# A change to a kernel

A Trainium2 kernel in raw Bass. Each change is traced through the code before it is run; then its result is given, and at the end why.

## The inputs

From the reference program:

~~~python
kernel_name = 'mk_seq_preln_d1_jaxref_r8_5134b7'
~~~

The reference program's inputs, by name, type and shape:

~~~text
L0_attn_x: float32 [4, 1024, 128]
L0_attn_time_decay: float32 [128]
L0_attn_time_mix_k: float32 [1, 1, 128]
L0_attn_time_mix_v: float32 [1, 1, 128]
L0_attn_time_mix_r: float32 [1, 1, 128]
L0_attn_Wk: float32 [128, 128]
L0_attn_Wv: float32 [128, 128]
L0_attn_Wr: float32 [128, 128]
L0_attn_Wo: float32 [128, 128]
L0_attn_ln_g: float32 [128]
L0_attn_ln_b: float32 [128]
L0_ffn_ew: float32 [6, 3]
L0_ffn_act_w: float32 [6]
L0_ffn_We: float32 [20, 128, 128]
L0_ffn_be: float32 [20, 128]
L0_ffn_Wq: float32 [6, 128, 128]
L0_ffn_Wk: float32 [6, 128, 128]
L0_ffn_Wv: float32 [6, 128, 128]
L0_ffn_Wo: float32 [6, 128, 128]
L0_ffn_ln_g: float32 [128]
L0_ffn_ln_b: float32 [128]
~~~

## The kernel

This version passes the check below. Parts that the changes do not touch are left out, as marked.

~~~python
from contextlib import ExitStack
# ... lines 2 to 8 stand in the diff
P = 128
BANK = 512
NODES = 6
MAX_PREV = 5
H = 8
VW = 32
# ... lines 15 to 22 stand in the diff
def ascending_runs(slots):
    runs = []
    for i, part in enumerate(slots):
        if runs and part == runs[-1][1] + runs[-1][2]:
            runs[-1][2] += 1
# ... lines 28 to 30 left out
def node_sources(c):
    first = sum(min(i + 1, MAX_PREV) for i in range(c))
    n = min(c + 1, MAX_PREV)
    return (first + n - 1, first, first + n // 2), (c - n, c - n + n // 2)
def build(nc, x, time_decay, mix_k, mix_v, mix_r, Wk, Wv, Wr, Wo, ln_g, ln_b, ew, act_w, We, be,
          fWq, fWk, fWv, fWo, fln_g, fln_b, out):
    B, S, D = x.shape
    DH = D // H
    NCH = S // P
    NHALF = S // BANK
    CPB = BANK // P
    NR = HG * CPB
    UNITS = NODES * B
    GPU = (H // HG) * NHALF
    UC = GPU * NCH
# ... lines 46 to 52 stand in the diff
    LAST_STEP = STEPS + 2 * NCH
    ctx = ExitStack()
    with ctx:
        def sb(name, shape, dt=F32):
            return ctx.enter_context(nc.sbuf_tensor(name, shape, dt))
        def dram(name, shape, dt=F32):
            return nc.dram_tensor(name, shape, dt, kind="Internal").ap()
        def sem(name):
            return ctx.enter_context(nc.semaphore(name))
        def sems(names):
# ... lines 63 to 81 stand in the diff
        den_pack = sb("den_pack", [P, H * S // P])
        rden_pack = sb("rden_pack", [P, H * S // P])
        w_edge_q = sb("w_edge_q", [P, NODES, D])
        w_q = sb("w_q", [P, NODES, D])
        w_o = sb("w_o", [P, NODES, D])
        w_k_fold = sb("w_k_fold", [P, NODES, D])
        w_v_fold = sb("w_v_fold", [P, NODES, D])
        v_bias = sb("v_bias", [P, NODES, D])
        col = sb("col", [P, 64])
        ident = sb("ident", [P, P])
        carried_col = sb("carried_col", [P, B, 2])
        out_g = sb("out_g", [P, D])
# ... lines 94 to 102 stand in the diff
        rstd = sb("rstd", [P, 2 * B + 1, CPB])
        neg_half = sb("neg_half", [P, CPB])
        mixing = sb("mixing", [P, 6, BANK])
        mixing_xT = sb("mixing_xT", [P, BANK + 1])
        w_time_t = sb("w_time_t", [P, 7, D])
        bank = [ctx.enter_context(nc.psum_tensor(f"bank{i}", [P, BANK], F32)) for i in range(8)]
        ST_BANKS, MAX_BANKS, CTX_BANK, MISC = (0, 1, 2), (3, 4, 5), 6, 7
        p_wt, p_we, p_be, p_fold, p_mt, p_mk, p_mv, p_mr, p_mo, p_mt2 = sems(
            "p_wt p_we p_be p_fold p_mt p_mk p_mv p_mr p_mo p_mt2")
        p_st, p_mx, p_ctx, p_q, p_kh, p_qh, p_v, p_o, p_ft, p_last = sems(
# ... lines 113 to 139 stand in the diff
        raw_wq = we_t[:, 18:18 + NODES, :]
        DMA = 16
        TIME_LOADS = 4 + 1 + 3 + 2
# ... lines 143 to 156 stand in the diff
                      raw[:, :, :].rearrange("p u s -> p (u s)")[:, 0:BANK + 1], own_xT, own_xT, own_xT, own_xT]
        EARLY = 4
        x_nat = [node_ring[:, b, 1, :] for b in range(B)]
        last_y, last_x2, last_den = (mixing_f[:, k * S:(k + 1) * S] for k in range(3))
        td = col[:, C_TD:C_TD + 1].to_broadcast([P, BANK])
        def half_of(hf):
            return slice(hf * BANK, (hf + 1) * BANK)
# ... lines 164 to 167 left out
        MIX_STAGES = 18
        EARLY_AT = ((0, 0), (1, 2), (2, 6), (3, 8))
        WEIGHTS_AT, UNIT0_AT = 8, 2 + MIX_STAGES
        FOLDS_AT = UNIT0_AT + 3 - NODES
        TURNS = 8 + MIX_STAGES + 1
        LATE_AT = ((4, -13), (5, 6), (6, 25), (7, 44))
        def late_stages(s):
            return [(i, s - at) for i, at in LATE_AT if 0 <= s - at < MIX_STAGES]
        def early_stages(t):
# ... lines 177 to 182 stand in the diff
            turns = [0]
            def any_bank():
                turns[0] += 1
                return turns[0] % 4
            def free_bank(i):
                if i in freed:
                    e.wait_ge(*freed[i])
                return bank[i]
            def turn_four(i, srcs, signal):
# ... lines 192 to 194 left out
                done.then_inc(signal, 1)
            def mix(i, k, pick):
# ... lines 197 to 203 left out
                if k in (PROJ_K, PROJ_V, PROJ_R):
# ... lines 205 to 209 left out
                    e.matmul(bk[:, :], w_time_t[:, 2 * n + 1, :], xT[:, 0:BANK], start=False, stop=True).then_inc(
                        (p_mk, p_mv, p_mr)[n], 1)
                    freed[at] = ((a_ek, v_ekv, a_er)[n], i + 1)
                if k == OUT:
# ... lines 214 to 217 left out
                    else:
                        e.wait_ge(g_gate, i + 1 - EARLY)
# ... lines 220 to 310 left out
            def stages(s, half):
                u, r = divmod(s, UC)
                nxt, prev = u + 1, u - 1
# ... lines 314 to 337 left out
            e.wait_ge(d_time, DMA * TIME_LOADS)
# ... lines 339 to 346 left out
            for t in range(TURNS):
# ... lines 348 to 350 left out
                if 0 <= w < 3:
                    if w == 0:
                        e.wait_ge(d_weights, DMA * WEIGHT_LOADS)
# ... lines 354 to 366 left out
                if z == 0:
                    e.wait_ge(a_fold, 1)
# ... lines 369 to 377 left out
            e.wait_ge(a_fold, NODES)
            ring = 0
            for s in range(-LOOKAHEAD, LAST_STEP):
                for j in range(HG):
                    n = HG * s + j
                    if 0 <= s < STEPS:
                        G, chunk = divmod(s, NCH)
                        u, g = divmod(G, GPU)
                        hg, qh = divmod(g, NHALF)
                        h = hg * HG + j
                        i = ST_BANKS[n % 3]
                        if n >= 3:
                            e.wait_ge(a_exp, n - 2)
# ... lines 391 to 409 stand in the diff
                            e.wait_ge(v_mx, ring - 2)
                        elif i in freed:
# ... lines 412 to 419 stand in the diff
                        G = (s + LOOKAHEAD - 1) // NCH
                        if j == 3 and s % NCH == 2 and 0 <= G < GROUPS:
                            i = MAX_BANKS[ring % 3]
                            e.wait_ge(v_mx, ring - 2)
                            e.wait_ge(v_cmb, G + 1)
                            e.transpose(bank[i][0:NR, 0:P], max_col[:, G % 2, :], ident[:, :]).then_inc(p_mx, 1)
                            ring += 1
                z = s - 1
                if 0 <= z < STEPS:
                    G, chunk = divmod(z, NCH)
                    u, g = divmod(G, GPU)
                    hg = g // NHALF
                    e.wait_ge(a_exp, HG * z + HG)
                    if chunk == 0:
# ... lines 434 to 437 left out
                        if G > 0:
                            e.wait_ge(a_cv, G)
# ... lines 440 to 443 left out
        def scalar_program(e):
            def mix(i, k):
# ... lines 446 to 452 left out
                if k == PROJ_K:
                    e.wait_ge(p_mk, i + 1)
                    e.activation(ek, bank[where["k", i]][:, :], ACT.Exp).then_inc(a_ek, 1)
                if k == PROJ_R:
                    e.wait_ge(p_mr, i + 1)
                    e.activation(er, bank[where["r", i]][:, :], ACT.Exp, scale=-1.0).then_inc(a_er, 1)
                if k == DEN and i < EARLY:
                    e.wait_ge(a_er, i + 1)
                    e.activation(er, er, ACT.Copy, bias=1.0).then_inc(a_r1, 1)
                if k == TURN2:
                    e.wait_ge(p_mt2, i + 1)
                    e.activation(node_ring[:, i // 2, 0, half_of(i % 2)], bank[where["turn2", i]][:, :],
                                 ACT.Copy).then_inc(a_node, 1)
            def replicate_bias(c):
# ... lines 467 to 469 left out
                e.activation(we_t[:, 12 + c, :], be_cols[:, ev:ev + 1].to_broadcast([P, P]), ACT.Copy).then_inc(a_rep, 1)
            def fold(c):
# ... lines 472 to 474 left out
                if c == 0:
                    e.wait_ge(d_weights, DMA * WEIGHT_LOADS)
# ... lines 477 to 483 left out
                e.activation(col[:, C_BK + c:C_BK + c + 1], bk[:, 3 * P:3 * P + 1], ACT.Copy, scale=ewk).then_inc(a_fold, 1)
            def evict_q(u, hf):
                c, b = divmod(u, B)
                e.wait_ge(p_q, 2 * u + hf + 1)
                if c == 0:
                    e.wait_ge(d_x2_out[b], DMA * NHALF)
                    e.wait_ge(a_fold, 1)
                elif c < NODES - 1:
                    e.wait_ge(d_spill[b], DMA * c)
                e.activation(node_ring[:, b, (c + 1) % 2, half_of(hf)], bank[where["q", u, hf]][:, :], ACT.Identity,
                             bias=col[:, C_BQ + c:C_BQ + c + 1]).then_inc(a_q, 1)
            def evict_head_k(u, hf):
                c, _ = divmod(u, B)
                e.wait_ge(p_kh, 2 * u + hf + 1)
                if u > 0:
# ... lines 499 to 517 stand in the diff
                if b > 0:
                    e.wait_ge(d_out, DMA * b)
                e.activation(last_y[:, half_of(hf)], bank[MISC][:, :], ACT.Copy).then_inc(a_ft, 1)
            def last_turn(hf):
                e.wait_ge(p_last, 2 * hf + 2)
                if hf == 0:
                    e.wait_ge(d_out, DMA * (B - 1))
                e.activation(last_y[:, half_of(hf)], bank[MISC][:, :], ACT.Copy).then_inc(a_last, 1)
            def stages(s, half):
                u, r = divmod(s, UC)
                nxt, prev = u + 1, u - 1
                if 1 <= nxt < UNITS:
                    k = r - shift_of(nxt)
                    if half == 0:
                        if k in (0, 1):
                            evict_q(nxt, k)
                        if k in (2, 3):
# ... lines 535 to 544 stand in the diff
                    last_turn(0)
                if (s, half) == (STEPS + 6, 0):
                    last_turn(1)
                if half == 1:
                    for i, k in late_stages(s):
                        mix(i, k)
            e.wait_ge(d_time, DMA * TIME_LOADS)
# ... lines 552 to 559 left out
            e.activation(w_time_t[:, 6, :], bk[:, 3 * P:4 * P], ACT.Copy).then_inc(a_wt, 1)
            for t in range(TURNS):
# ... lines 562 to 564 left out
                if 0 <= w < 3:
                    e.wait_ge(p_we, w + 1)
                    e.activation(we_t[:, 4 * w:4 * w + 4, :].rearrange("p n d -> p (n d)"), bank[where["edge", w]][:, :],
                                 ACT.Copy).then_inc(a_we, 1)
                if w == 3:
                    e.wait_ge(p_be, 1)
                    e.activation(be_cols, bank[where["be"]][:, 0:NE], ACT.Copy).then_inc(a_be, 1)
# ... lines 572 to 578 left out
                z = t - UNIT0_AT
                if z == 0:
                    for hf in range(NHALF):
                        evict_head_k(0, hf)
                    for hf in range(NHALF):
                        evict_q(0, hf)
# ... lines 585 to 595 stand in the diff
                    if 0 <= s < STEPS:
                        i = ST_BANKS[n % 3]
                        if n == 0:
                            e.wait_ge(p_mt2, EARLY)
                        if n >= E_SLOTS and (n - E_SLOTS) % HG in (0, 2):
                            e.wait_ge(p_ctx, (n - E_SLOTS) // HG + 1)
                        e.wait_ge(p_st, n + 1)
                        e.activation(e_ring[:, n % E_SLOTS, :], bank[i][:, :], ACT.Exp, scale=EXP_SCALE).then_inc(a_exp, 1)
                    if j % 2:
                        stages(s, j // 2)
                if s > 0 and s % NCH == 0 and s // NCH <= GROUPS:
                    G = s // NCH - 1
                    if G >= 2:
                        e.wait_ge(d_ctx[G % 2], ctx_moves(G - 2))
                    if G - 2 >= LAST * GPU:
                        e.wait_ge(d_last_den, DMA * HG * (G - LAST * GPU))
                    e.wait_ge(p_ctx, NCH * (G + 1))
                    e.activation(raw[:, G % 2, :], bank[CTX_BANK][:, :], ACT.Copy).then_inc(a_cv, 1)
# ... lines 614 to 619 left out
        def vector_program(e):
            own = [0]
            def step(done):
                own[0] += 1
                done.then_inc(v_own, 1)
            def after():
                e.wait_ge(v_own, own[0])
# ... lines 627 to 631 left out
            def inverse(area, of_variance, signal):
# ... lines 633 to 637 left out
                e.tensor_scalar(vareps[:, area, :], meanvar[:, area, :, 1], *of_variance, ALU.mult, ALU.add).then_inc(signal, 1)
# ... lines 639 to 644 left out
            def mix(i, k):
# ... lines 646 to 659 left out
                if k == TURN:
# ... lines 661 to 664 left out
                    else:
# ... lines 666 to 668 left out
                        e.tensor_copy(xT[:, 0:1], mixing_xTs[i - 1][:, BANK:BANK + 1]).then_inc(v_pad, 1)
                if k == PROJ_V:
                    e.wait_ge(p_mv, i + 1)
                    e.wait_ge(a_ek, i + 1)
                    e.tensor_tensor(ekv, bank[where["v", i]][:, :], ek, ALU.mult).then_inc(v_ekv, 1)
                if k == DEN:
# ... lines 675 to 677 left out
                    e.tensor_tensor_scan(y, td, ek, 0.0 if hf == 0 else keep[0], ALU.mult, ALU.add).then_inc(v_den, 1)
# ... lines 679 to 688 left out
                if k == PRODUCT:
                    if i < EARLY:
                        e.wait_ge(a_r1, i + 1)
                    else:
                        e.wait_ge(g_r1, i - EARLY + 1)
                    e.wait_ge(v_den, i + 1)
                    e.scalar_tensor_tensor(out=er, in0=y, scalar=WKV_EPS, in1=er, op0=ALU.add, op1=ALU.mult).then_inc(v_prod, 1)
# ... lines 696 to 700 left out
                if k == GATE and i < EARLY:
                    e.wait_ge(v_inv, 2 * i + 2)
                    after()
                    e.tensor_tensor(ekv, num, ek, ALU.mult).then_inc(v_gate, 1)
                if k == OUT:
                    e.wait_ge(p_mo, i + 1)
                    e.tensor_tensor(xs, bank[where["out", i]][:, :], xs, ALU.add).then_inc(v_x2, 1)
# ... lines 708 to 712 left out
                if k == APPLY2:
                    e.wait_ge(g_rs2, i + 1)
                    if i >= EARLY:
                        e.wait_ge(g_gate, i - EARLY + 1)
                    apply(num, xs, i).then_inc(v_n2, 1)
            def order_heads():
                e.wait_ge(d_weights, DMA * WEIGHT_LOADS)
                for dst, raw_ in ((w_k_fold, raw_w[:, W_KV:W_KV + NODES, :]), (w_q, raw_wq)):
                    e.tensor_copy(dst[:, :, :].rearrange("p n (d h) -> p n d h", h=H),
                                  raw_.rearrange("p n (h d) -> p n d h", h=H)).then_inc(v_order, 1)
# ... lines 723 to 738 stand in the diff
                bias = v_bias[:, c, :].rearrange("p (o h d) -> p o h d", o=1, h=H).to_broadcast([P, CPB, H, DH])
                if u >= 2:
                    e.wait_ge(p_ctx, UC * (u - 1))
                if u == 1 and hf == 0:
                    e.wait_ge(p_mt2, EARLY)
                if u == 0:
                    e.wait_ge(a_fold, NODES)
# ... lines 746 to 749 left out
            def add_out(u, hf):
# ... lines 751 to 753 left out
                e.tensor_tensor(node, bank[MISC][:, :], node, ALU.add).then_inc(v_oa, 1)
            def final_norm(u, k):
# ... lines 756 to 759 left out
                if k % 3 == 0:
                    e.wait_ge(a_ft, n)
# ... lines 762 to 767 left out
            def last_invert(hf, k):
                den = last_den[:, hf * BANK + k * P:hf * BANK + (k + 1) * P]
                if k == 0:
                    e.wait_ge(d_last_den, DMA * HG * (3 + hf))
                step(e.reciprocal(den, den))
            def last_normalise(hf):
                after()
                e.wait_ge(d_ctx[hf], ctx_moves(LAST * GPU + 2 + hf))
                e.tensor_tensor(ctxT[:, half_of(hf)], ctxT[:, half_of(hf)], last_den[:, half_of(hf)], ALU.mult).then_inc(v_ctx, 1)
            def last_add(hf):
                node = node_ring[:, B - 1, NODES % 2, half_of(hf)]
                e.wait_ge(p_last, 2 * hf + 1)
                e.tensor_tensor(node, bank[MISC][:, :], node, ALU.add).then_inc(v_lo, 1)
            def last_norm(hf, k):
                y = last_y[:, half_of(hf)]
                if k == 0:
                    e.wait_ge(a_last, hf + 1)
# ... lines 785 to 790 left out
            def last_affine(hf):
# ... lines 792 to 799 left out
                e.wait_ge(d_x2_last[hf], DMA)
                e.tensor_tensor(y, y, x2, ALU.add).then_inc(v_z, 1)
            def stages(s, half):
                u, r = divmod(s, UC)
                nxt, prev = u + 1, u - 1
# ... lines 805 to 847 left out
            e.wait_ge(d_time, DMA * TIME_LOADS)
            e.tensor_scalar(col[:, C_OMM:C_OMM + 3], col[:, C_MIX:C_MIX + 3], -1.0, 1.0, ALU.mult, ALU.add).then_inc(v_omm, 1)
# ... lines 850 to 862 left out
                        evict_v(0, hf)
            ring = 0
            for s in range(-LOOKAHEAD, LAST_STEP):
                for j in range(HG):
# ... lines 867 to 873 stand in the diff
                        e.tensor_reduce(max_half[:, G % 2, row, kh:kh + 1], bank[MAX_BANKS[ring % 3]][:, :],
                                        AX_X, ALU.max).then_inc(v_mx, 1)
                        ring += 1
                    if j % 2:
                        stages(s, j // 2)
# ... lines 879 to 888 stand in the diff
                    e.wait_ge(v_mx, ring)
                    e.tensor_reduce(max_col[:, G % 2, :], max_half[:, G % 2, :, :], AX_X, ALU.max).then_inc(v_cmb, 1)
        def negated(G):
            return min(NCH * HG * (G + 1) + HG, NCH * HG * GROUPS) + G + 1
        def gpsimd_program(e):
            latest, counts = [], {}
            def signal(done, to):
                counts[to] = counts.get(to, 0) + 1
                done.then_inc(to, 1)
                latest[:] = [to, counts[to]]
            def step(done):
                signal(done, g_own)
            def after():
                if latest:
                    e.wait_ge(*latest)
# ... lines 904 to 906 left out
            def mix(i, k):
# ... lines 908 to 914 left out
                if k == DEN and i >= EARLY:
                    e.wait_ge(a_er, i + 1)
                    after()
                    signal(e.tensor_scalar(er, er, 1.0, None, ALU.add), g_r1)
                if k == GATE and i >= EARLY:
# ... lines 920 to 950 stand in the diff
                signal(e.tensor_tensor(ctxT[:, :], ctxT[:, :], rden_bc[:, :], ALU.mult), g_norm)
            def affine(u):
                b = u % B
                y3 = last_y.rearrange("p (k c) -> p k c", c=D)
                g3, b3 = (t[:, :].rearrange("p (o c) -> p o c", o=1).to_broadcast([P, NCH, D]) for t in (out_g, out_b))
                e.wait_ge(v_fn, 2 * b + 2)
                after()
                step(e.tensor_tensor(y3, y3, g3, ALU.mult))
                after()
                step(e.tensor_tensor(y3, y3, b3, ALU.add))
                after()
                e.wait_ge(d_x2in, DMA * (b + 1))
                after()
                signal(e.tensor_tensor(last_y, last_y, last_x2, ALU.add), g_out)
# ... lines 965 to 979 stand in the diff
                    if prev // B == NODES - 1:
                        if (r, half) in ((17, 1), (19, 0)):
                            e.wait_ge(v_fvar, 2 * (prev % B) + (r - 17) // 2 + 1)
                            power(2 * B, g_rsf)
# ... lines 984 to 988 left out
                        power(2 * B, g_rsl)
                if half == 1:
                    for i, k in late_stages(s):
                        mix(i, k)
# ... lines 993 to 998 stand in the diff
                            pattern=[[-1, P]], channel_multiplier=1), g_ident)
            after()
            signal(e.memset(v_aug[:, 0, :, :, DH:VW], 1.0), g_vones)
# ... lines 1002 to 1020 stand in the diff
            for s in range(-LOOKAHEAD, LAST_STEP):
                for half in range(2):
                    stages(s, half)
        def sync_program(e):
            def load_x(b):
                e.dma_start(x_nat[b].rearrange("p (k c) -> p k c", c=D),
                            x[b].rearrange("(k p) c -> p k c", p=P)).then_inc(d_x[b], DMA)
            def column(dst, src_):
                e.dma_start(dst, src_.rearrange("(p a) -> p a", a=1)).then_inc(d_time, DMA)
            def spread(dst, src_, n):
                e.dma_start(dst, src_.rearrange("(a n) -> a n", a=1).to_broadcast([P, n])).then_inc(d_weights, DMA)
            def mix(i, k):
                b, hf = divmod(i, 2)
                if k == STAT2:
                    e.wait_ge(v_x2, i + 1)
                    e.dma_start(x2_dram[b, :, hf * CPB:(hf + 1) * CPB, :],
                                xs_of(i).rearrange("p (k c) -> p k c", c=D)).then_inc(d_x2_out[b], DMA)
                if k == TURN2 and hf == 1:
# ... lines 1039 to 1066 stand in the diff
                    return
                node = node_sources(c)[1][which] + 1
                e.wait_ge(d_spill[b], DMA * (node + 1))
                if which == 0:
                    e.wait_ge(p_v, 2 * u)
                else:
                    e.wait_ge(p_kh, 2 * u + 2)
                e.dma_start(src[:, :], node_dram[node, b]).then_inc(d_src, DMA)
            def move_max(G):
# ... lines 1076 to 1088 stand in the diff
                r = G % 2
                e.wait_ge(a_cv, G + 1)
                if g == 0 and u > 0:
                    e.wait_ge(p_o, 2 * u)
                if u == LAST:
                    for j in range(HG):
                        h = hg * HG + j
                        e.dma_start(last_den[h * DH:(h + 1) * DH, half_of(qh)],
                                    raw[j * VW + DH:(j + 1) * VW, r, :]).then_inc(d_last_den, DMA)
                for j in range(HG):
                    h = hg * HG + j
                    e.dma_start(ctxT[h * DH:(h + 1) * DH, half_of(qh)], raw[j * VW:j * VW + DH, r, :]).then_inc(d_ctx[r], DMA)
                if u < LAST:
                    e.dma_start(den_dram[u % 2, hg * HG:(hg + 1) * HG, half_of(qh)], raw[DH:P:VW, r, :]).then_inc(d_ctx[r], DMA)
            def load_den(u):
                for r in range(2):
                    e.wait_ge(d_ctx[r], ctx_moves(u * GPU + 2 + r))
                e.dma_start(den_pack[:, :], den_dram[u % 2].rearrange("h (a s) -> (h a) s", s=H * S // P)).then_inc(d_den_in, DMA)
            def spread_rden(u):
                e.wait_ge(v_rec, u + 1)
                e.dma_start(rden_dram[u % 2].rearrange("h (a s) -> (h a) s", s=H * S // P), rden_pack[:, :]).then_inc(d_rden_out, DMA)
                e.wait_ge(d_rden_out, DMA * (u + 1))
                if u > 0:
                    e.wait_ge(g_norm, u)
                else:
                    e.wait_ge(p_mr, EARLY)
                for h in range(H):
                    e.dma_start(rden_bc[h * DH:(h + 1) * DH, :],
                                rden_dram[u % 2, h:h + 1, :].to_broadcast([DH, S])).then_inc(d_rden_in, DMA)
# ... lines 1118 to 1121 left out
            def load_final_x2(u):
                b = u % B
                if b > 0:
                    e.wait_ge(g_out, b)
                e.dma_start(last_x2.rearrange("p (k c) -> p k c", c=D), x2_dram[b]).then_inc(d_x2in, DMA)
            def store_final(u):
                b = u % B
                e.wait_ge(g_out, b + 1)
                e.dma_start(out[b].rearrange("(k p) c -> p k c", p=P),
                            last_y.rearrange("p (k c) -> p k c", c=D)).then_inc(d_out, DMA)
            def load_last_x2(hf):
                if hf == 0:
                    e.wait_ge(g_out, B - 1)
                e.dma_start(last_x2[:, half_of(hf)].rearrange("p (k c) -> p k c", c=D),
                            x2_dram[B - 1][:, hf * CPB:(hf + 1) * CPB, :]).then_inc(d_x2_last[hf], DMA)
            def store_last(hf):
                e.wait_ge(v_z, hf + 1)
                e.dma_start(out[B - 1, hf * BANK:(hf + 1) * BANK, :].rearrange("(k p) c -> p k c", p=P),
                            last_y[:, half_of(hf)].rearrange("p (k c) -> p k c", c=D)).then_inc(d_out, DMA)
            def stages(s, half):
                u, r = divmod(s, UC)
                nxt, prev = u + 1, u - 1
                if half == 0:
                    if 1 <= nxt < UNITS:
                        k = r - shift_of(nxt)
                        if r == 0:
                            load_source(nxt, 0)
                        if k == 6:
# ... lines 1150 to 1158 stand in the diff
                    if s % NCH == 4 and 0 <= G < GROUPS:
                        move_max(G)
                    G = (s - 9) // NCH
                    if s % NCH == 1 and 0 <= G < GROUPS and G % GPU:
                        move_ctx(G)
                    G = (s - 15) // NCH
                    if s % NCH == 7 and 0 <= G < GROUPS and G % GPU == 0:
# ... lines 1166 to 1190 left out
            for i, w in enumerate((Wk, Wv, Wr, Wo)):
                e.dma_start(raw_w[:, W_TIME + i, :], w).then_inc(d_time, DMA)
# ... lines 1193 to 1200 left out
            e.dma_start(be_rows, be).then_inc(d_weights, DMA)
            for c in range(NODES):
                (eq, ek_, ev), _ = node_sources(c)
                e.dma_start(w_edge_q[:, c, :], We[eq]).then_inc(d_weights, DMA)
                e.dma_start(raw_w[:, WE_KV + c, :], We[ek_]).then_inc(d_weights, DMA)
                e.dma_start(raw_w[:, WE_KV + NODES + c, :], We[ev]).then_inc(d_weights, DMA)
            for dst, w in ((raw_w[:, W_KV:W_KV + NODES, :], fWk), (raw_w[:, W_KV + NODES:W_KV + 2 * NODES, :], fWv),
                           (raw_wq, fWq), (w_o[:, :, :], fWo)):
                e.dma_start(dst, w.rearrange("n i o -> i n o")).then_inc(d_weights, DMA)
            spread(out_g[:, :], fln_g, D)
            spread(out_b[:, :], fln_b, D)
            for b in range(2, B):
                load_x(b)
            for t in range(TURNS):
                for i, k in early_stages(t):
                    mix(i, k)
                z = t - UNIT0_AT
# ... lines 1218 to 1227 stand in the diff
            e.wait_ge(d_out, DMA * (B - 1 + NHALF))
            for b in range(B):
                e.wait_ge(d_spill[b], DMA * (SPILLED + 1))
                e.wait_ge(d_x2_out[b], DMA * NHALF)
            for r in range(2):
                e.wait_ge(d_ctx[r], ctx_moves(GROUPS - 2 + r))
# ... lines 1234 to 1268 left out
~~~

## The check

Each version is built for the chip and then run in the instruction-level simulator with its race detector on. The run must end, and the outputs must be finite and agree with the reference within bounds. A version can fail by a data race, a semaphore race, a deadlock, NaN or inf, wrong values, a read of memory that it has not written, or a refusal by the build. The simulator fills memory that was never written with NaN and refuses most reads of bytes that still belong to an earlier tile. The race detector takes semaphore waits and drains, with what follows from them, as order. Queue order serves between TensorE's matmuls and transposes, except in the row-tile case below; on another engine it does not order a compute instruction's write after an earlier compute instruction's read, whatever the distance. It also counts as data races, when nothing orders them, two engines on one PSUM bank and 32-partition quadrant, reads included; two matmuls from different row tiles of one tiling mode into one bank and quadrant; and two Pool instructions in which different Q7 cores both read or both write the same 16 partitions, the cores being counted from each operand's start partition. A wait on an engine's compute instruction covers its earlier compute instructions. Most reads of SBUF or PSUM bytes last written under another tensor's name are refused, padding included.

## Change 1, to the kernel above

~~~diff
--- before.py
+++ after.py
@@ -2,7 +2,7 @@
 import concourse.bass as bass
 from concourse import mybir
 F32 = mybir.dt.float32
-BF16 = mybir.dt.bfloat16
+F32R = mybir.dt.float32r
 ALU = mybir.AluOpType
 ACT = mybir.ActivationFunctionType
 AX_X = mybir.AxisListType.X
@@ -15,8 +15,8 @@
 HG = P // VW
 LOOKAHEAD = 14
 E_SLOTS = 10
-Q_SLOTS = (0, 1, 2, 0, 1, 0)
-K_SLOTS = (0, 1, 0, 1, 0, 2)
+Q_SLOTS = (0, 1, 0)
+K_SLOTS = (0, 0, 1)
 LN_EPS = 1e-5
 LN_EPS_OUT = 1e-6
 WKV_EPS = 1e-8
@@ -46,7 +46,9 @@
     GROUPS = UNITS * GPU
     STEPS = UNITS * UC
     SPLIT = DH * len(Q_SLOTS)
-    AUG = SPLIT + 3
+    AUG = SPLIT + 2
+    ROWS = P // 2
+    PAIRS = H // 2
     EXP_SCALE = DH ** -0.5
     SPILLED = NODES - 3
     LAST = UNITS - 1
@@ -63,19 +65,20 @@
             return [sem(n) for n in names.split()]
         x2_dram = dram("x2_dram", [B, P, NCH, D])
         node_dram = dram("node_dram", [SPILLED + 1, B, P, S])
-        part_dram = dram("part_dram", [2, 2, 3, P, S], BF16)
-        max_dram = dram("max_dram", [2, 3, NR, P], BF16)
+        part_dram = dram("part_dram", [2, 2, 2, P, S])
         den_dram = dram("den_dram", [2, H, S])
         rden_dram = dram("rden_dram", [2, H, S])
+        with ExitStack() as first:
+            scratch = [first.enter_context(nc.sbuf_tensor(f"scratch{i}", [P, 2, PAIRS * S], F32)) for i in range(2)]
+        q_aug = sb("q_aug", [P, 2, PAIRS, S])
+        k_aug = sb("k_aug", [P, 2, PAIRS, S])
         node_ring = sb("node_ring", [P, B, 2, S])
-        q_aug = sb("q_aug", [P, 2, H, S], BF16)
-        k_aug = sb("k_aug", [P, 2, H, S], BF16)
         e_ring = sb("e_ring", [P, E_SLOTS, BANK])
         v_aug = sb("v_aug", [P, 2, NCH, H, VW])
         src = sb("src", [P, S])
-        q_part = sb("q_part", [P, 3, S], BF16)
-        k_part = sb("k_part", [P, 3, S], BF16)
-        rest = sb("rest", [P, S])
+        q_part = sb("q_part", [P, 2, S])
+        k_part = sb("k_part", [P, 2, S])
+        ones = sb("ones", [2, P])
         raw = sb("raw", [P, 2, BANK])
         ctxT = sb("ctxT", [P, S])
         rden_bc = sb("rden_bc", [P, S])
@@ -94,9 +97,7 @@
         out_b = sb("out_b", [P, D])
         max_half = sb("max_half", [P, 2, NR, 2])
         max_col = sb("max_col", [P, 2, NR])
-        max_neg = sb("max_neg", [NR, 2, P])
-        max_rest = sb("max_rest", [NR, 2, P])
-        max_part = sb("max_part", [NR, 2, 3, P], BF16)
+        max_part = sb("max_part", [NR, 2, 2, P])
         stats = sb("stats", [P, 2 * B + 1, CPB, 6])
         meanvar = sb("meanvar", [P, 2 * B + 1, CPB, 2])
         vareps = sb("vareps", [P, 2 * B + 1, CPB])
@@ -113,27 +114,25 @@
             "p_st p_mx p_ctx p_q p_kh p_qh p_v p_o p_ft p_last")
         a_td, a_wt, a_we, a_be, a_rep, a_fold, a_xT, a_ek, a_er, a_r1, a_node = sems(
             "a_td a_wt a_we a_be a_rep a_fold a_xT a_ek a_er a_r1 a_node")
-        a_exp, a_q, a_k1, a_k2, a_q1, a_q2, a_cv, a_ft, a_last = sems("a_exp a_q a_k1 a_k2 a_q1 a_q2 a_cv a_ft a_last")
+        a_exp, a_q, a_k1, a_q1, a_cv, a_ft, a_last = sems("a_exp a_q a_k1 a_q1 a_cv a_ft a_last")
         v_own, v_omm, v_order, v_var, v_y, v_pad, v_ekv, v_den, v_prod, v_inv, v_gate, v_x2, v_var2, v_n2 = sems(
             "v_own v_omm v_order v_var v_y v_pad v_ekv v_den v_prod v_inv v_gate v_x2 v_var2 v_n2")
         v_mx, v_cmb, v_kr, v_qr, v_v, v_rec, v_oa, v_fvar, v_fn, v_ctx, v_lo, v_lvar, v_z = sems(
             "v_mx v_cmb v_kr v_qr v_v v_rec v_oa v_fvar v_fn v_ctx v_lo v_lvar v_z")
         g_own, g_half, g_ident, g_vones, g_kones, g_rs1, g_rs2, g_rsf, g_rsl, g_r1, g_gate = sems(
             "g_own g_half g_ident g_vones g_kones g_rs1 g_rs2 g_rsf g_rsl g_r1 g_gate")
-        g_k3, g_q3, g_split, g_norm, g_out = sems("g_k3 g_q3 g_split g_norm g_out")
+        g_norm, g_out = sems("g_norm g_out")
         d_time, d_weights, d_out, d_src, d_x2in, d_part_q, d_part_k, d_aug = sems(
             "d_time d_weights d_out d_src d_x2in d_part_q d_part_k d_aug")
         d_den_in, d_rden_out, d_rden_in, d_last_den = sems("d_den_in d_rden_out d_rden_in d_last_den")
         d_x, d_x2_out, d_spill = ([sem(f"{n}{b}") for b in range(B)] for n in ("d_x", "d_x2_out", "d_spill"))
-        d_max_out, d_max_in, d_ctx, d_x2_last = (
-            [sem(f"{n}{i}") for i in range(2)] for n in ("d_max_out", "d_max_in", "d_ctx", "d_x2_last"))
+        d_max_in, d_ctx, d_x2_last, d_ones = (
+            [sem(f"{n}{i}") for i in range(2)] for n in ("d_max_in", "d_ctx", "d_x2_last", "d_ones"))
         C_TD, C_MIX, C_OMM, C_LNG, C_LNB = 0, 1, 4, 7, 8
         C_EW, C_ACTW, C_BQ, C_BK = 9, 27, 33, 39
-        q_aug_f = q_aug[:, :, :, :].rearrange("p u h s -> p u (h s)").bitcast(F32)
-        k_aug_f = k_aug[:, :, :, :].rearrange("p u h s -> p u (h s)").bitcast(F32)
-        raw_w = q_aug_f[:, 0, :].rearrange("p (n d) -> p n d", d=D)
+        raw_w = scratch[0][:, 0, :].rearrange("p (n d) -> p n d", d=D)
         WE_KV, W_KV, W_TIME = 0, 2 * NODES, 4 * NODES
-        we_t = k_aug_f[:, 0, :].rearrange("p (n d) -> p n d", d=D)
+        we_t = scratch[1][:, 0, :].rearrange("p (n d) -> p n d", d=D)
         NE = We.shape[0]
         be_rows = we_t[0:NE, 30, :]
         be_cols = we_t[:, 24, 0:NE]
@@ -143,14 +142,14 @@
         WEIGHT_LOADS = 2 + 1 + 3 * NODES + 4 + 2
         AUG_LOADS_K = len(ascending_runs(K_SLOTS))
         AUG_LOADS_Q = len(ascending_runs(Q_SLOTS))
-        AUG_ALL = DMA * (AUG_LOADS_K + AUG_LOADS_Q)
+        AUG_ALL = DMA * 2 * (AUG_LOADS_K + AUG_LOADS_Q)
         def halves(t):
             return [t[:, k * BANK:(k + 1) * BANK] for k in range(t.shape[1] // BANK)]
         e_ring_f = e_ring[:, :, :].rearrange("p n s -> p (n s)")
         mixing_f = mixing[:, :, :].rearrange("p n s -> p (n s)")
         v_aug_1 = v_aug[:, 1, :, :, :].rearrange("p k h d -> p (k h d)")
         own_set = halves(mixing_f)[:5]
-        mixing_sets = [own_set, halves(q_aug_f[:, 1, 0:5 * BANK]), halves(e_ring_f[:, 0:5 * BANK]),
+        mixing_sets = [own_set, halves(scratch[0][:, 1, 0:5 * BANK]), halves(e_ring_f[:, 0:5 * BANK]),
                        halves(v_aug_1) + halves(src)[:1], own_set, own_set, own_set, own_set]
         own_xT = mixing_xT[:, :]
         mixing_xTs = [own_xT, rden_bc[:, 0:BANK + 1], e_ring_f[:, 7 * BANK:8 * BANK + 1],
@@ -177,6 +176,10 @@
             return [(i, t - at) for i, at in EARLY_AT if 0 <= t - at < MIX_STAGES]
         def shift_of(u):
             return 1 if u == 1 else 0
+        def max_tile(t):
+            pair, rest = divmod(t, 4 * CPB)
+            qt, rest = divmod(rest, 4)
+            return 2 * pair + 1 - rest % 2, qt, rest // 2
         where = {}
         def tensor_program(e):
             freed = {}
@@ -391,19 +394,22 @@
                         elif i in freed:
                             e.wait_ge(*freed[i])
                         if j == 0 and chunk == 0:
-                            if G == 0:
-                                e.wait_ge(g_kones, 2)
-                            e.wait_ge(d_max_in[G % 2], DMA * (G // 2 + 1))
-                        e.matmul(bank[i][:, :], k_aug[0:AUG, u % 2, h, chunk * P:(chunk + 1) * P],
-                                 q_aug[0:AUG, u % 2, h, half_of(qh)], start=True, stop=True).then_inc(p_st, 1)
+                            if g == 0 and u < 2:
+                                e.wait_ge(d_ones[u], DMA * 2)
+                            e.wait_ge(d_max_in[G % 2], DMA * 2 * HG * (G // 2 + 1))
+                        first = (h % 2) * ROWS
+                        e.matmul(bank[i][:, :],
+                                 k_aug[first:first + AUG, u % 2, h // 2, chunk * P:(chunk + 1) * P].bitcast(F32R),
+                                 q_aug[first:first + AUG, u % 2, h // 2, half_of(qh)].bitcast(F32R),
+                                 start=True, stop=True).then_inc(p_st, 1)
                     m = HG * (s + LOOKAHEAD) + j
                     if m < GROUPS * NCH * HG:
                         G, t = divmod(m, NCH * HG)
                         u, g = divmod(G, GPU)
                         hg, qh = divmod(g, NHALF)
-                        row, kh = divmod(t, NHALF)
-                        hj, qt = divmod(row, CPB)
+                        hj, qt, kh = max_tile(t)
                         h = hg * HG + hj
+                        first = (h % 2) * ROWS
                         q0 = qh * BANK + qt * P
                         i = MAX_BANKS[ring % 3]
                         if ring >= 3:
@@ -412,8 +418,9 @@
                             e.wait_ge(*freed[i])
                         if t == 0 and g == 0:
                             e.wait_ge(d_aug, AUG_ALL * (u + 1))
-                        e.matmul(bank[i][:, :], q_aug[0:SPLIT, u % 2, h, q0:q0 + P],
-                                 k_aug[0:SPLIT, u % 2, h, half_of(kh)], start=True, stop=True).then_inc(p_mx, 1)
+                        e.matmul(bank[i][:, :], q_aug[first:first + SPLIT, u % 2, h // 2, q0:q0 + P].bitcast(F32R),
+                                 k_aug[first:first + SPLIT, u % 2, h // 2, half_of(kh)].bitcast(F32R),
+                                 start=True, stop=True).then_inc(p_mx, 1)
                         ring += 1
                     if j % 2:
                         stages(s, j // 2)
@@ -499,19 +506,13 @@
                     e.wait_ge(d_part_k, DMA * u)
                 else:
                     e.wait_ge(a_fold, 1)
-                e.activation(k_part[:, 0, half_of(hf)], bank[where["kh", u, hf]][:, :], ACT.Identity,
+                e.activation(k_part[:, 0, half_of(hf)].bitcast(F32R), bank[where["kh", u, hf]][:, :], ACT.Identity,
                              bias=col[:, C_BK + c:C_BK + c + 1]).then_inc(a_k1, 1)
             def evict_head_q(u, hf):
                 e.wait_ge(p_qh, 2 * u + hf + 1)
                 if u > 0:
                     e.wait_ge(d_part_q, DMA * u)
-                e.activation(q_part[:, 0, half_of(hf)], bank[where["qh", u, hf]][:, :], ACT.Copy).then_inc(a_q1, 1)
-            def second_k(u, hf):
-                e.wait_ge(v_kr, 2 * u + hf + 1)
-                e.activation(k_part[:, 1, half_of(hf)], rest[:, half_of(hf)], ACT.Copy).then_inc(a_k2, 1)
-            def second_q(u, hf):
-                e.wait_ge(v_qr, 2 * u + hf + 1)
-                e.activation(q_part[:, 1, half_of(hf)], rest[:, half_of(hf)], ACT.Copy).then_inc(a_q2, 1)
+                e.activation(q_part[:, 0, half_of(hf)].bitcast(F32R), bank[where["qh", u, hf]][:, :], ACT.Copy).then_inc(a_q1, 1)
             def final_turn(u, hf):
                 b = u % B
                 e.wait_ge(p_ft, 2 * b + hf + 1)
@@ -535,10 +536,6 @@
                             evict_head_k(nxt, k - 2)
                         if k in (5, 6):
                             evict_head_q(nxt, k - 5)
-                    if k == 4:
-                        second_k(nxt, half)
-                    if k == 7:
-                        second_q(nxt, half)
                 if 0 <= prev < LAST and half == 0 and prev // B == NODES - 1 and r in (15, 16):
                     final_turn(prev, r - 15)
                 if (s, half) == (STEPS, 0):
@@ -585,11 +582,6 @@
                 if z == 2:
                     for hf in range(NHALF):
                         evict_head_q(0, hf)
-                    for hf in range(NHALF):
-                        second_k(0, hf)
-                if z == 4:
-                    for hf in range(NHALF):
-                        second_q(0, hf)
             for s in range(-LOOKAHEAD, LAST_STEP):
                 for j in range(HG):
                     n = HG * s + j
@@ -723,16 +715,13 @@
             def rest_k(u, hf):
                 c, _ = divmod(u, B)
                 e.wait_ge(a_k1, 2 * u + hf + 1)
-                if u > 0:
-                    e.wait_ge(g_q3, 2 * u)
-                e.scalar_tensor_tensor(out=rest[:, half_of(hf)], in0=bank[where["kh", u, hf]][:, :],
+                e.scalar_tensor_tensor(out=k_part[:, 1, half_of(hf)].bitcast(F32R), in0=bank[where["kh", u, hf]][:, :],
                                        scalar=col[:, C_BK + c:C_BK + c + 1], in1=k_part[:, 0, half_of(hf)],
                                        op0=ALU.add, op1=ALU.subtract).then_inc(v_kr, 1)
             def rest_q(u, hf):
                 e.wait_ge(a_q1, 2 * u + hf + 1)
-                e.wait_ge(g_k3, 2 * u + 2)
-                e.tensor_tensor(rest[:, half_of(hf)], bank[where["qh", u, hf]][:, :], q_part[:, 0, half_of(hf)],
-                                ALU.subtract).then_inc(v_qr, 1)
+                e.tensor_tensor(q_part[:, 1, half_of(hf)].bitcast(F32R), bank[where["qh", u, hf]][:, :],
+                                q_part[:, 0, half_of(hf)], ALU.subtract).then_inc(v_qr, 1)
             def evict_v(u, hf):
                 c, _ = divmod(u, B)
                 k0 = hf * CPB
@@ -867,7 +856,8 @@
                     m = HG * (s + LOOKAHEAD) + j
                     if m < GROUPS * NCH * HG:
                         G, t = divmod(m, NCH * HG)
-                        row, kh = divmod(t, NHALF)
+                        hj, qt, kh = max_tile(t)
+                        row = hj * CPB + qt
                         if t == 0 and G >= 2:
                             e.wait_ge(v_cmb, G - 1)
                         e.wait_ge(p_mx, ring + 1)
@@ -879,10 +869,14 @@
                         G = (s + LOOKAHEAD - 1) // NCH
                         if j == 3 and s % NCH == 2 and 0 <= G < GROUPS:
                             if G >= 2:
-                                e.wait_ge(g_split, G - 1)
+                                e.wait_ge(d_max_in[G % 2], DMA * 2 * HG * (G // 2))
                             e.wait_ge(p_mx, ring + 1)
-                            e.tensor_scalar(max_neg[:, G % 2, :], bank[MAX_BANKS[ring % 3]][0:NR, 0:P], -1.0, None,
-                                            ALU.mult).then_inc(v_mx, 1)
+                            high, low = (max_part[:, G % 2, i, :] for i in range(2))
+                            rows = bank[MAX_BANKS[ring % 3]][0:NR, 0:P]
+                            step(e.tensor_scalar(high.bitcast(F32R), rows, -1.0, None, ALU.mult))
+                            after()
+                            e.scalar_tensor_tensor(out=low.bitcast(F32R), in0=rows, scalar=-1.0, in1=high, op0=ALU.mult,
+                                                   op1=ALU.subtract).then_inc(v_mx, 1)
                             ring += 1
                 G = (s + LOOKAHEAD) // NCH
                 if s % NCH == 1 and G < GROUPS:
@@ -920,31 +914,6 @@
                     e.wait_ge(v_inv, 2 * i + 2)
                     after()
                     signal(e.tensor_tensor(ekv, num, ek, ALU.mult), g_gate)
-            def third_k(u, hf):
-                e.wait_ge(a_k2, 2 * u + hf + 1)
-                after()
-                signal(e.tensor_tensor(k_part[:, 2, half_of(hf)], rest[:, half_of(hf)], k_part[:, 1, half_of(hf)],
-                                ALU.subtract), g_k3)
-            def third_q(u, hf):
-                e.wait_ge(a_q2, 2 * u + hf + 1)
-                after()
-                signal(e.tensor_tensor(q_part[:, 2, half_of(hf)], rest[:, half_of(hf)], q_part[:, 1, half_of(hf)],
-                                ALU.subtract), g_q3)
-            def split_max(G):
-                r = G % 2
-                p = [max_part[:, r, i, :] for i in range(3)]
-                neg, left = max_neg[:, r, :], max_rest[:, r, :]
-                if G >= 2:
-                    e.wait_ge(d_max_out[r], DMA * (G // 2))
-                e.wait_ge(v_mx, negated(G))
-                after()
-                step(e.tensor_copy(p[0], neg))
-                after()
-                step(e.tensor_tensor(left, neg, p[0], ALU.subtract))
-                after()
-                step(e.tensor_copy(p[1], left))
-                after()
-                signal(e.tensor_tensor(p[2], left, p[1], ALU.subtract), g_split)
             def normalise(u):
                 e.wait_ge(d_rden_in, DMA * H * (u + 1))
                 after()
@@ -965,15 +934,6 @@
             def stages(s, half):
                 u, r = divmod(s, UC)
                 nxt, prev = u + 1, u - 1
-                if 1 <= nxt < UNITS:
-                    k = r - shift_of(nxt)
-                    if k == 4:
-                        third_k(nxt, half)
-                    if k == 7:
-                        third_q(nxt, half)
-                G = (s + LOOKAHEAD - 2) // NCH
-                if half == 0 and s % NCH == 3 and 0 <= G < GROUPS:
-                    split_max(G)
                 if 0 <= prev < LAST:
                     if half == 0 and r == 11:
                         normalise(prev)
@@ -993,6 +953,8 @@
             after()
             signal(e.memset(neg_half[:, :], -0.5), g_half)
             after()
+            signal(e.memset(ones[:, :], 1.0), g_kones)
+            after()
             step(e.memset(ident[:, :], 0.0))
             after()
             signal(e.affine_select(out=ident[:, :], in_=ident[:, :], compare_op=ALU.not_equal, fill=1.0, base=0,
@@ -1002,19 +964,6 @@
             for t in range(TURNS):
                 for i, k in early_stages(t):
                     mix(i, k)
-                z = t - UNIT0_AT
-                if z == -2:
-                    after()
-                    signal(e.memset(k_aug[SPLIT:AUG, 1, :, :].rearrange("p h s -> p (h s)"), 1.0), g_kones)
-                if z == 2:
-                    for hf in range(NHALF):
-                        third_k(0, hf)
-                if z == 4:
-                    for hf in range(NHALF):
-                        third_q(0, hf)
-            e.wait_ge(a_fold, NODES)
-            after()
-            signal(e.memset(k_aug[SPLIT:AUG, 0, :, :].rearrange("p h s -> p (h s)"), 1.0), g_kones)
             e.wait_ge(p_mt2, EARLY)
             after()
             signal(e.memset(v_aug[:, 1, :, :, DH:VW], 1.0), g_vones)
@@ -1039,28 +988,36 @@
                     e.wait_ge(a_node, i + 1)
                     e.dma_start(node_dram[0, b], node_ring[:, b, 0, :]).then_inc(d_spill[b], DMA)
             def store_k(u):
-                e.wait_ge(g_k3, 2 * u + 2)
+                e.wait_ge(v_kr, 2 * u + 2)
                 if u >= 2:
                     e.wait_ge(d_aug, AUG_ALL * (u - 1))
                 e.dma_start(part_dram[u % 2, 1].rearrange("p r s -> r p s"), k_part[:, :, :]).then_inc(d_part_k, DMA)
             def store_q(u):
-                e.wait_ge(g_q3, 2 * u + 2)
+                e.wait_ge(v_qr, 2 * u + 2)
                 e.dma_start(part_dram[u % 2, 0].rearrange("p r s -> r p s"), q_part[:, :, :]).then_inc(d_part_q, DMA)
-            def load_aug(u, side):
+            def load_aug(u, side, parity):
                 aug, slots = ((q_aug, Q_SLOTS), (k_aug, K_SLOTS))[side]
-                if side == 1:
-                    e.wait_ge(d_part_k, DMA * (u + 1))
-                else:
-                    e.wait_ge(d_part_q, DMA * (u + 1))
-                if u == 0:
-                    e.wait_ge(a_fold, NODES)
-                if u == 1:
-                    e.wait_ge(p_mt2, EARLY)
-                if u >= 2:
-                    e.wait_ge(p_st, HG * UC * (u - 1))
+                if parity == 0:
+                    if side == 1:
+                        e.wait_ge(d_part_k, DMA * (u + 1))
+                        if u == 0:
+                            e.wait_ge(a_fold, NODES)
+                        if u == 1:
+                            e.wait_ge(p_mt2, EARLY)
+                        if u >= 2:
+                            e.wait_ge(p_st, HG * UC * (u - 1))
+                    else:
+                        e.wait_ge(d_part_q, DMA * (u + 1))
+                first = parity * ROWS
                 for slot, p, n in ascending_runs(slots):
-                    e.dma_start(aug[slot * DH:(slot + n) * DH, u % 2, :, :],
-                                part_dram[u % 2, side, p:p + n].rearrange("p (d h) s -> (p d) h s", h=H)).then_inc(d_aug, DMA)
+                    e.dma_start(aug[first + slot * DH:first + (slot + n) * DH, u % 2, :, :],
+                                part_dram[u % 2, side, p:p + n].rearrange("p (d r o) s -> o (p d) r s", r=PAIRS, o=2)[parity]
+                                ).then_inc(d_aug, DMA)
+            def load_ones(buffer):
+                for parity in range(2):
+                    first = parity * ROWS + SPLIT
+                    e.dma_start(k_aug[first:first + 2, buffer, :, :].rearrange("p r (t s) -> p (r t) s", s=P),
+                                ones[:, :].rearrange("p (o s) -> p o s", o=1).to_broadcast([2, PAIRS * NCH, P])).then_inc(d_ones[buffer], DMA)
             def load_source(u, which):
                 c, b = divmod(u, B)
                 if c == 0:
@@ -1076,13 +1033,15 @@
                 u, g = divmod(G, GPU)
                 hg, qh = divmod(g, NHALF)
                 r = G % 2
-                e.wait_ge(g_split, G + 1)
-                e.dma_start(max_dram[r].rearrange("i n s -> n i s"), max_part[:, r, :, :]).then_inc(d_max_out[r], DMA)
-                e.wait_ge(d_max_out[r], DMA * (G // 2 + 1))
+                e.wait_ge(v_mx, negated(G))
                 if u >= 2 and g == 0:
                     e.wait_ge(p_st, HG * UC * (u - 1))
-                e.dma_start(q_aug[SPLIT:AUG, u % 2, hg * HG:(hg + 1) * HG, half_of(qh)],
-                            max_dram[r].rearrange("i (h t) s -> i h (t s)", h=HG)).then_inc(d_max_in[r], DMA)
+                for j in range(HG):
+                    h = hg * HG + j
+                    first = (h % 2) * ROWS + SPLIT
+                    for i in range(2):
+                        e.dma_start(q_aug[first + i:first + i + 1, u % 2, h // 2, half_of(qh)],
+                                    max_part[j * CPB:(j + 1) * CPB, r, i, :]).then_inc(d_max_in[r], DMA)
             def move_ctx(G):
                 u, g = divmod(G, GPU)
                 hg, qh = divmod(g, NHALF)
@@ -1150,9 +1109,10 @@
                             store_k(nxt)
                         if k == 8:
                             store_q(nxt)
-                        if k == 9:
-                            load_aug(nxt, 0)
-                            load_aug(nxt, 1)
+                        if k in (8, 9):
+                            load_aug(nxt, 1, k - 8)
+                        if k in (11, 12):
+                            load_aug(nxt, 0, k - 11)
                         if r == 23:
                             load_source(nxt, 1)
                     G = (s + LOOKAHEAD - 3) // NCH
@@ -1218,10 +1178,15 @@
                 if z == 2:
                     store_k(0)
                 if z == 3:
-                    load_aug(0, 1)
+                    for parity in range(2):
+                        load_aug(0, 1, parity)
+                    load_ones(0)
                 if z == 4:
                     store_q(0)
-                    load_aug(0, 0)
+                    for parity in range(2):
+                        load_aug(0, 0, parity)
+            e.wait_ge(p_mt2, EARLY)
+            load_ones(1)
             for s in range(-LOOKAHEAD, LAST_STEP):
                 for half in range(2):
                     stages(s, half)
~~~

### Trace

1. Hunks in order.
- F32R replaces BF16; Q_SLOTS, K_SLOTS, AUG, ROWS and PAIRS change.
- part_dram goes to two F32 parts; max_dram, rest, max_neg and max_rest go.
- scratch[0..1] is allocated and released before q_aug and k_aug, which become F32 [P,2,PAIRS,S]; ones and d_ones are new.
- a_k2, a_q2, g_k3, g_q3, g_split and d_max_out go.
- raw_w, we_t and mixing set 1 move to scratch.
- max_tile reorders the maximum tiles.
- Score and maximum matmuls use F32R at row 0 or 64.
- ACT and DVE write both parts of k_part and q_part; DVE writes both parts of max_part.
- gpsimd loses the splits and gains a memset of ones.
- load_aug splits by parity; load_ones and the eight-DMA move_max are new.

2. Sizes. The code implies D=128, H=8, DH=16; taking S=1024 and B=4 gives UC=32, GPU=4, NR=16. SPLIT=48, AUG=50, ROWS=64. Each aug is 2·4·1024·4 = 32 KiB, as the bf16 form was. The two parts add 4 KiB, rest gives back 4 KiB, ones adds 512 B, and the max buffers shrink by about 1.5 KiB. Space does not grow.

3. Slots. `ascending_runs` on (0,1,0) gives (slot 0, part 0, 2) and (2,0,1); on (0,0,1) it gives (0,0,1) and (1,0,2). The products are q0k0+q1k0+q0k1. AUG_ALL = 16·2·4 = 128, and load_aug issues 2 runs × 2 parities × 2 sides = 8 DMAs = 128. In "p (d r o) s -> o (p d) r s" the partition steps are 128·1024 for p and 8·1024 for d, and 16 d's make one p, so (p d) merges. Head d·8+2r+o is h=2r+o, matching `h // 2` and `h % 2`.

4. Do row tiles 0 and 64 collide in a bank? Score n uses bank n%3 and alternates parity, so n and n+3 come from different row tiles. `e.wait_ge(a_exp, n - 2)` means the exp of n-3 has read its result first. Maximum tiles use banks 3–5 under `v_mx, ring - 2`, which covers ring-3. Adjacent tiles of the two streams run side by side, but in distinct banks. First uses go through `freed`. Ordered.

5. max_tile: t=0 gives (1,0,0), t=1 (0,0,0), t=2 (1,0,1), t=15 (0,3,1), t=31 (2,3,1). All 32 triples appear, and vector computes row = hj·CPB+qt from the same function.

6. Maximum split: at s=-6, G=0, 36 reductions are done and the second instruction makes v_mx 37. `negated(0)` = 32+4+1 = 37. The first instruction increments v_own and `after()` waits on it before high is read. The second has one PSUM input and one SBUF input, which is legal for DVE. For G=2 the overwrite waits d_max_in[0] ≥ 16·8·1 = 128, exactly the eight DMAs of G=0; for G=95 it waits 128·47. G+2's moves need v_mx from after that wait, so increments of two groups cannot mix.

7. move_max shapes. The destination is [1,512], the source [4,128]: equal counts, different shapes. Other printed DMAs match shapes. Could the builder refuse? The Trainium skill, on DMA engine choice, takes the largest k dividing both patterns' slowest dims and so treats the two sides separately; it records copies whose sides are split differently. Nothing printed forbids it. The order is right: source row j·4+qt, column s goes to qt·128+s. The doubt over the builder remains.

8. Is ones written before load_ones reads it? sync does not wait g_kones. In the TURN2 stage sync waits `a_node, i + 1` for i=1 at turn 19, before load_ones(0) at turn 23. a_node follows p_mt2, which takes APPLY2's result after `g_rs2`, and gpsimd signals g_rs2 after the memset. Some links of that chain are omitted lines, but the engines' data demand them. The destination views [2,32,128] agree with the broadcast, rows 48–49 and 112–113; two DMAs make the 32 that tensor awaits in d_ones.

9. Aliasing. q_aug buffer 0 overlays raw_w, k_aug buffer 0 overlays we_t, q_aug buffer 1 overlays mixing set 1. load_aug(0,1,0) waits `a_fold, NODES` at z=3, and q's load, load_ones(0) and every move_max follow it on sync. For u=1, sync waits `p_mt2, EARLY` before load_ones(1) and before the loop. The DMA reading `x_nat[0]` to x2_dram is covered because evict_q(0) waits d_x2_out[0]. Are bytes read under a wrong name? Matmuls read only rows 0–49 and 64–113; the loads, the ones and the max DMAs write all of them as q_aug or k_aug.

10. Removed waits. g_q3 and g_k3 protected rest, which is gone. The second part's overwrite is protected through a_k1 or a_q1: ACT first waited d_part_k or d_part_q at 16·u. store_k waits v_kr 2u+2, and rest_k itself waits a_k1, so both parts are complete. g_split's role passes to v_mx and d_max_in. gpsimd's dropped a_fold wait guarded only the k_aug memset.

11. Buffer reuse and d_aug. For u=2, side 1 parity 0 waits p_st ≥ 128, ending unit 0's scores; later loads follow on the queue. At u=23 the value is 2816. Can d_aug's counts mix? Loads for u≥2 wait p_st of unit u-2, and PE waited for d_aug of unit u-1 before those last scores, so earlier counts are complete. For u=1, move_max(0) on sync waits v_mx, hence p_mx, hence d_aug 128.

12. Deadlock. q loads finish at r=12 (13 for u=1) and PE needs them at r=18. store_q at k=8 needs rest_q, which fed the old chain at k=7. move_max at 8G-4 precedes its use at 8G; vector's wait at 8G-6 concerns moves issued at 8G-20. No cycle appears.

13. F32R. Writers use `bitcast(F32R)`, so high is rounded and low holds the remainder; the aug tiles receive those bytes through F32-to-F32 DMAs, without a cast. Would a builder check want the DMA typed as F32R? The Trainium skill does not say. Dropping q1k1 loses a second-order term, and maximum errors cancel between numerator and denominator.

14. Weighing: no race, missing write or cycle survives. The residual doubts are build refusals over the unequal DMA shapes and F32R producers. The riskiest new access is load_ones(0) reading ones with no wait of its own, closed by `e.wait_ge(a_node, i + 1)`. The forecast is a pass.

Verdict before the run: it passes the check (chance of passing: 71 in 100).

### Result

The version passed the check. It also gave the right result on a Trainium2 chip.

## Why change 1 passed

A near version failed with a semaphore race:

~~~text
SemaphoreRace: PE (I-398) waits for semaphore $186 d_ones >= 32, which can be met by SP (I-34809) (incremented it to 16), SP (I-34810) (incremented it to 32) and also by SP (I-34821) (incremented it to 48), SP (I-34822) (incremented it to 64): on hardware the wait may pass after either.
~~~

From that version to this one:

~~~diff
--- before.py
+++ after.py
@@ -123,10 +123,10 @@
             "g_own g_half g_ident g_vones g_kones g_rs1 g_rs2 g_rsf g_rsl g_r1 g_gate")
         g_norm, g_out = sems("g_norm g_out")
-        d_time, d_weights, d_out, d_src, d_x2in, d_part_q, d_part_k, d_aug, d_ones = sems(
-            "d_time d_weights d_out d_src d_x2in d_part_q d_part_k d_aug d_ones")
+        d_time, d_weights, d_out, d_src, d_x2in, d_part_q, d_part_k, d_aug = sems(
+            "d_time d_weights d_out d_src d_x2in d_part_q d_part_k d_aug")
         d_den_in, d_rden_out, d_rden_in, d_last_den = sems("d_den_in d_rden_out d_rden_in d_last_den")
         d_x, d_x2_out, d_spill = ([sem(f"{n}{b}") for b in range(B)] for n in ("d_x", "d_x2_out", "d_spill"))
-        d_max_in, d_ctx, d_x2_last = (
-            [sem(f"{n}{i}") for i in range(2)] for n in ("d_max_in", "d_ctx", "d_x2_last"))
+        d_max_in, d_ctx, d_x2_last, d_ones = (
+            [sem(f"{n}{i}") for i in range(2)] for n in ("d_max_in", "d_ctx", "d_x2_last", "d_ones"))
         C_TD, C_MIX, C_OMM, C_LNG, C_LNB = 0, 1, 4, 7, 8
         C_EW, C_ACTW, C_BQ, C_BK = 9, 27, 33, 39
@@ -396,5 +396,5 @@
                         if j == 0 and chunk == 0:
                             if g == 0 and u < 2:
-                                e.wait_ge(d_ones, DMA * 2 * (u + 1))
+                                e.wait_ge(d_ones[u], DMA * 2)
                             e.wait_ge(d_max_in[G % 2], DMA * 2 * HG * (G // 2 + 1))
                         first = (h % 2) * ROWS
@@ -1018,5 +1018,5 @@
                     first = parity * ROWS + SPLIT
                     e.dma_start(k_aug[first:first + 2, buffer, :, :].rearrange("p r (t s) -> p (r t) s", s=P),
-                                ones[:, :].rearrange("p (o s) -> p o s", o=1).to_broadcast([2, PAIRS * NCH, P])).then_inc(d_ones, DMA)
+                                ones[:, :].rearrange("p (o s) -> p o s", o=1).to_broadcast([2, PAIRS * NCH, P])).then_inc(d_ones[buffer], DMA)
             def load_source(u, which):
                 c, b = divmod(u, B)
~~~

The easiest place to break is the completion count of `load_ones`. It issues two DMAs per buffer on SP: buffer 0 at `z == 3`, and buffer 1 after `e.wait_ge(p_mt2, EARLY)`. Nothing printed on SP waits for the first pair to finish before the second pair is issued.

In the near version all four DMAs incremented one `d_ones`, and unit 0's wait was `DMA * 2 * (u + 1)`, which is 32. The message says that I-34809 and I-34810 (to 32) can meet PE's wait I-398, and so can I-34821 and I-34822 (to 48 and 64). By program order the first two are likely buffer 0's and the last two buffer 1's.

Here `.then_inc(d_ones[buffer], DMA)` and `e.wait_ge(d_ones[u], DMA * 2)` give each buffer its own semaphore. Each receives exactly two increments of 16, so 32 can only mean both parities of that buffer.

The deciding rule comes from the message and from the Trainium skill on DMA: a semaphore shared by DMAs in flight can reach a count before the earlier DMA has landed, since up to 16 engines finish independently. The skill asks for one semaphore per in-flight slot. A chip run of the near version: not run.

The trace in hindsight. The forecast was right. The trace's pass rested chiefly on steps 6, 8, 9 and 11, which traced counts and waits. Step 8 counts "the 32 that tensor awaits in d_ones" but never asks whether buffer 1's two DMAs could fill it; step 11 asks that question only of d_aug. The per-buffer semaphore, the line that closes the near version's fault, is therefore used but not tested.

Step 8's "at turn 19" rests on TURN2's stage number, which is left out, and part of its g_rs2 chain is in omitted lines. The result settles that the build accepts the [4,128] to [1,512] DMAs of step 7 and the F32R bytes moved as F32 of step 13.

To carry over. When a change adds one-time loads into two buffers, and the first buffer's wait counts only that buffer's loads, check that no later buffer's DMA can raise the semaphore that this wait counts, unless the first load's completion is waited for before the later one is issued.
